# Reordering the setup of the second-layer coefficients: pair columns regrouped by block halves, several fields per PSUM bank, W0 loaded in two pieces, and the accumulation of z rescheduled to follow

A Trainium2 kernel in raw Bass, reviewed for correctness before it was run.

## The reference

~~~python
import numpy as np
import jax
import jax.numpy as jnp
def _softmax(x, axis=-1):
    return jax.nn.softmax(x, axis=axis)
def _gelu(x):
    return jax.nn.gelu(x, approximate=True)
def _silu(x):
    return jax.nn.silu(x)
def _sigmoid(x):
    return jax.nn.sigmoid(x)
def _layernorm(x, axis=-1, eps=1e-05):
    m = jnp.mean(x, axis=axis, keepdims=True)
    v = jnp.var(x, axis=axis, keepdims=True)
    return (x - m) / jnp.sqrt(v + eps)
def _scatter_add(tgt, idx, src, axis=0):
    return tgt.at[idx].add(src)
def _segment_sum(src, seg, n):
    return jax.ops.segment_sum(src, seg, n)
kernel_name = 'mk_rec_standalone_d1_rec_r8_6adf0b'
def setup_inputs(seed: int=0):
    np.random.seed(seed)
    _w = jnp.asarray
    def _rec_inputs():
        import jax
        import jax.numpy as jnp
        _rk = jax.random.key(seed)
        r_x = -0.000611745 + 1.00059 * jax.random.normal(jax.random.fold_in(_rk, 1), (512, 39, 64), jnp.float32)
        return r_x
    r_x = _rec_inputs()
    def _L0_rec_setup():
        import jax, jax.numpy as jnp
        import numpy as np
        B, M, D = (1024, 39, 64)
        H1, H2 = (128, 128)
        def _cin_forward(x, Ws):
            x0 = x
            h = x
            outs = []
            for W in Ws:
                h = jnp.einsum('bid,bjd,ijh->bhd', x0, h, W)
                outs.append(h)
            out = jnp.concatenate(outs, axis=1)
            return out.sum(axis=-1)
        key = jax.random.key(seed)
        kx, k0, k1 = jax.random.split(key, 3)
        x = jax.random.normal(kx, (B, M, D), dtype=jnp.float32)
        W0 = jax.random.uniform(k0, (M, M, H1), minval=-0.05, maxval=0.05, dtype=jnp.float32)
        W1 = jax.random.uniform(k1, (M, H1, H2), minval=-0.05, maxval=0.05, dtype=jnp.float32)
        return {'x': x, 'W0': W0, 'W1': W1}
    _L0_rec_all = _L0_rec_setup()
    _L0_rec_in = {k: v for k, v in _L0_rec_all.items() if k in ('W0', 'W1')}
    del _L0_rec_all
    return {'r_x': r_x, 'L0_rec_W0': _L0_rec_in['W0'], 'L0_rec_W1': _L0_rec_in['W1']}
def reference(r_x, L0_rec_W0, L0_rec_W1):
    import jax
    import jax.numpy as jnp
    def _L0_rec_ref(x, W0, W1):
        import jax, jax.numpy as jnp
        import numpy as np
        B, M, D = (1024, 39, 64)
        H1, H2 = (128, 128)
        def _cin_forward(x, Ws):
            x0 = x
            h = x
            outs = []
            for W in Ws:
                h = jnp.einsum('bid,bjd,ijh->bhd', x0, h, W)
                outs.append(h)
            out = jnp.concatenate(outs, axis=1)
            return out.sum(axis=-1)
        return _cin_forward(x, (W0, W1))
    y = _L0_rec_ref(r_x, L0_rec_W0, L0_rec_W1)
    return y
_drawn_inputs = setup_inputs
def setup_inputs(seed=0):
    import zlib
    import numpy as np
    out = dict(_drawn_inputs(seed))
    spreads = {}
    factors = {}
    for name, (base, spread) in spreads.items():
        noise = np.random.default_rng([zlib.crc32(name.encode()), seed]).standard_normal(out[name].shape)
        drawn = base * np.exp(spread * noise) if base else spread * noise
        out[name] = jnp.asarray(drawn.astype(out[name].dtype))
    for name, factor in factors.items():
        out[name] = (out[name] * factor).astype(out[name].dtype)
    return out
~~~

## The kernel before

This version passed the check below.

~~~python
from contextlib import ExitStack
from itertools import product as every
import concourse.bass as bass
from concourse import mybir
F32 = mybir.dt.float32
ALU = mybir.AluOpType
FIELDS = 39
BLOCKS = {"P": (0, 7), "Q": (7, 7), "S": (14, 7), "p": (21, 6), "q": (27, 6), "s": (33, 6), "A": (0, 20), "B": (21, 18)}
LONE = 20
WINDOWS = ["PQB", "QBS", "BSP", "pqA", "qAs", "Asp"]
WIDE = 32
LISTED = 115
SINGLES = 10
PAIRED = LISTED - SINGLES
def block(name):
    first, n = BLOCKS[name]
    return list(range(first, first + n))
def window(w):
    return [f for name in WINDOWS[w] for f in block(name)]
ROW_W = [f for name in "pqAsp" + "PQBSP" for f in block(name)]
ROW_D = [f for name in "PQS" for f in block(name) + block(name)[:3]] + [f for name in "pqs" for f in block(name) + block(name)[:2]]
D_B = len(ROW_D)
ROW_D += block("B")
D_SINGLES = len(ROW_D)
ROW_D += block("p")[3:] + block("P") + block("Q") + block("p")[:3] + block("s")[3:] + block("S") + block("q") + block("s")[:4]
WINDOW_AT = [44, 51, 58, 0, 6, 12]
D_AT = {"P": 0, "Q": 10, "S": 20, "p": 30, "q": 38, "s": 46}
D_LONE = 26
TRIANGLES = [(0, 10, 0, "P"), (1, 10, 1, "Q"), (2, 10, 2, "S"), (0, 49, 3, "p"), (3, 10, 4, "q"), (3, 58, 5, "s")]
RECTANGLES = [
    (1, 38, 1, "P", 0, 7, "Q", 0, 7), (1, 87, 1, "Q", 0, 4, "S", 0, 7), (2, 87, 2, "Q", 4, 7, "S", 0, 7),
    (2, 38, 2, "S", 0, 7, "P", 0, 7), (0, 70, 3, "s", 0, 6, "p", 0, 6), (0, 106, 3, "p", 0, 3, "q", 0, 3),
    (3, 31, 4, "p", 3, 6, "q", 0, 6), (3, 49, 4, "p", 0, 3, "q", 3, 6), (3, 79, 5, "q", 0, 6, "s", 0, 6)]
LONE_LISTS = [(0, 38, 0, 0, 11), (2, 108, 2, 11, 18)]
PARTS = [[(0, 0, 49), (3, 49, 115)], [(1, 0, 115)], [(2, 0, 115)], [(4, 0, 58), (5, 58, 115)]]
def run_slot(n, m):
    if 2 * m <= n:
        return m * n
    return (n - m) * n + m
def w0_pairs():
    pairs = [(a, b) for a in block("P") + block("Q") + block("S") for b in block("B")]
    for x, y in ("PQ", "QS", "SP", "pq", "qs", "sp"):
        pairs += [(f, g) for f in block(x) for g in block(y)]
    for x in "PQSpqs":
        n = len(block(x))
        pairs += [(block(x)[j], block(x)[j + m]) for m in range(n) for j in range(n - m)]
    return pairs
W0_PAIRS = w0_pairs()
Y_WIDTH = len(W0_PAIRS)
Y_COLUMN = {frozenset(pair): c for c, pair in enumerate(W0_PAIRS)}
assert Y_WIDTH == FIELDS * (FIELDS + 1) // 2
def affine(at, counts):
    zero = (0,) * len(counts)
    start = at(*zero)
    steps = [at(*(zero[:k] + (1,) + zero[k + 1:])) - start if n > 1 else 0 for k, n in enumerate(counts)]
    for index in every(*(range(n) for n in counts)):
        assert at(*index) == start + sum(s * i for s, i in zip(steps, index))
    return start, list(zip(steps, counts))
def cin_kernel(nc: bass.Bass, x_w: bass.AP, x_d: bass.AP, w0: bass.AP, w1: bass.AP, c1: bass.AP, out: bass.AP):
    P, ALL_PAIRS, W_WORDS = x_w.shape
    D_WORDS = x_d.shape[2]
    HID = w1.shape[2]
    PAIRS = 64
    UNIT = 8
    FOUR = 4
    BATCHES = ALL_PAIRS // PAIRS
    UNITS = ALL_PAIRS // UNIT
    FOURS = ALL_PAIRS // FOUR
    B = 2 * PAIRS
    BANK = 512
    PROD = 4 * LISTED
    PRODS, WS, DS = 2, 2, 2
    IN_BATCH = PAIRS // UNIT
    EACH = PAIRED // IN_BATCH
    HALVES = [(0, EACH // 2), (EACH // 2, EACH)]
    REST = LISTED - IN_BATCH * EACH
    REST_HALVES = [(0, EACH // 2), (EACH // 2, REST)]
    WORDS = 56832
    assert B == P == HID == 128 and W_WORDS == len(ROW_W) and D_WORDS == len(ROW_D)
    ctx = ExitStack()
    with ctx:
        def sem(name):
            return ctx.enter_context(nc.semaphore(name))
        arena = ctx.enter_context(nc.sbuf_tensor("arena", [P, WORDS], F32))
        used = [0]
        def take(words):
            at = used[0]
            used[0] += words
            assert used[0] <= WORDS
            return at
        def view(start, *dims, rows=(0, P)):
            ap = [[WORDS, rows[1] - rows[0]]] + [[step, count] for step, count in dims]
            return bass.AP(arena, rows[0] * WORDS + start, ap)
        c0 = take(PAIRED * HID)
        s0 = [take(LISTED * B)]
        prod0 = take(PRODS * UNIT * PROD)
        w_0 = take(WS * UNIT * W_WORDS)
        d_0 = take(DS * UNIT * D_WORDS)
        t_0 = take(EACH * B)
        out_sb0 = take(2 * HID)
        ident0 = take(HID)
        c1_0 = take(SINGLES * HID)
        s0.append(take(LISTED * B))
        y0 = c0
        w1_0 = y0 + FIELDS * Y_WIDTH
        assert prod0 <= w1_0 and w1_0 + FIELDS * HID <= w_0
        z0 = s0[1]
        w0_0, w0_second0 = d_0, w_0
        c1_second0 = d_0 + Y_WIDTH
        assert REST <= EACH and w0_second0 + Y_WIDTH <= d_0 and c1_second0 + SINGLES * HID <= out_sb0
        banks = [ctx.enter_context(nc.psum_tensor(f"stage{i}", [P, BANK], F32)) for i in range(6)]
        out_ps = ctx.enter_context(nc.psum_tensor("out_ps", [P, BANK], F32))
        RING = len(banks)
        z_zeroed = sem("z_zeroed")
        ident_zeroed = sem("ident_zeroed")
        ident_ready = sem("ident_ready")
        w0_loaded = sem("w0_loaded")
        w0_ready = sem("w0_ready")
        w1_loaded = [sem(f"w1_loaded{i}") for i in range(3)]
        c1_loaded = sem("c1_loaded")
        c1_ready = sem("c1_ready")
        z_copied = sem("z_copied")
        z_begun = sem("z_begun")
        z_ready = sem("z_ready")
        filled = sem("filled")
        emptied = sem("emptied")
        w_loaded = [sem(f"w_loaded{i}") for i in range(WS)]
        d_loaded = [sem(f"d_loaded{i}") for i in range(DS)]
        prod_ready = sem("prod_ready")
        singles_ready = sem("singles_ready")
        staged = sem("staged")
        weighed = sem("weighed")
        out_free = sem("out_free")
        out_stored = sem("out_stored")
        W1_PIECES = [(0, 6), (6, 18), (18, FIELDS)]
        Y_PARTS = [(0, Y_WIDTH // 2), (Y_WIDTH // 2, Y_WIDTH)]
        Y_BANKS = FIELDS * len(Y_PARTS)
        Y_BANKS_OF = {x: (block(x)[-1] + 1) * len(Y_PARTS) for x in "PQSpqs"}
        TURNS = [(k, min(FOUR, PAIRED - k)) for k in range(0, PAIRED, FOUR)]
        SETUP_BANKS = Y_BANKS + len(TURNS)
        def filled_through_unit(u):
            return SETUP_BANKS + UNIT // FOUR * (u + 1)
        def emptied_through_four(q):
            return SETUP_BANKS + 2 * (q + 1)
        def y_at(f, a, b):
            return y0 + f * Y_WIDTH + Y_COLUMN[frozenset((a, b))]
        def z_at(column, w, slot, i):
            return z0 + (slot - SINGLES) * B + WIDE * column + window(w).index(i)
        def triangle_runs():
            for column, slot, w, x in TRIANGLES:
                fields = block(x)
                for m in range(len(fields)):
                    for part in WINDOWS[w]:
                        yield column, slot + run_slot(len(fields), m), w, x, fields, m, part
        NOT_MET = {("QS", 1, "Q"), ("QS", 2, "P"), ("SP", 2, "S"), ("sp", 3, "q"), ("pq", 3, "p"), ("pq", 4, "s")}
        block_ = ctx.enter_context(nc.Block())
        @block_.gpsimd
        def _(pool):
            nc.gpsimd.memset(view(z0, (1, PAIRED * B)), 0.0).then_inc(z_zeroed, 1)
            ident = view(ident0, (1, HID))
            nc.gpsimd.memset(ident, 0.0).then_inc(ident_zeroed, 1)
            pool.wait_ge(ident_zeroed, 1)
            nc.gpsimd.affine_select(out=ident, in_=ident, compare_op=ALU.not_equal, fill=1.0, base=0,
                                    pattern=[[-1, HID]], channel_multiplier=1).then_inc(ident_ready, 1)
            pool.wait_ge(z_zeroed, 1)
            def own_term(counts, z, y):
                to, to_axes = affine(z, counts)
                at, axes = affine(y, counts)
                return nc.gpsimd.tensor_copy(view(to, *to_axes), view(at, *axes))
            def within_block(letter):
                for column, slot, w, x, fields, m, part in triangle_runs():
                    if part == x == letter:
                        own_term((len(fields) - m, len(fields)),
                                 lambda j, c: z_at(column, w, slot + j, fields[c]),
                                 lambda j, c: y_at(fields[c], fields[j], fields[j + m]))
            def with_second_block(letter):
                for column, slot, w, x, x0, x1, y, g0, g1 in RECTANGLES:
                    if x != letter:
                        continue
                    f, g, n = block(x)[x0:x1], block(y), g1 - g0
                    for m in range(len(g) - g0):
                        done = own_term((x1 - x0, min(g1, len(g) - m) - g0),
                                        lambda a, b: z_at(column, w, slot + a * n + b, g[g0 + b + m]),
                                        lambda a, b: y_at(f[a], g[g0 + b], g[g0 + b + m]))
                return done
            def with_lone():
                for column, slot, w, b0, b1 in LONE_LISTS:
                    for x, y in ("pp", "pq", "ps", "qq", "qs", "ss"):
                        f = [b for b in block(x) if b0 <= b - 21 < b1]
                        if not f:
                            continue
                        at, i = slot + f[0] - 21 - b0, block(y)
                        if x != y:
                            own_term((len(f), len(i)), lambda j, c: z_at(column, w, at + j, i[c]),
                                     lambda j, c: y_at(LONE, f[j], i[c]))
                            continue
                        for m in range(i[-1] - f[0] + 1):
                            own_term((min(len(f), i[-1] - f[0] + 1 - m),), lambda j: z_at(column, w, at + j, f[j] + m),
                                     lambda j: y_at(LONE, f[j], f[j] + m))
            for letter in "PQSpqs":
                pool.wait_ge(emptied, Y_BANKS_OF[letter])
                within_block(letter)
                if letter == "S":
                    with_lone()
                with_second_block(letter).then_inc(z_copied, 1)
            pool.wait_ge(filled, SETUP_BANKS)
            nc.gpsimd.memset(ident, 0.0).then_inc(out_free, 1)
        @block_.sync
        def _(sp):
            sp.dma_start(view(w0_0, (1, Y_WIDTH)), w0[0]).then_inc(w0_loaded, 16)
            sp.dma_start(view(w0_second0, (1, Y_WIDTH)), w0[1]).then_inc(w0_loaded, 16)
            for i, (f0, f1) in enumerate(W1_PIECES):
                sp.dma_start(view(w1_0 + f0 * HID, (HID, f1 - f0), (1, HID)), w1[:, f0:f1, :])\
                    .then_inc(w1_loaded[i], 16)
            sp.dma_start(view(c1_0, (1, SINGLES * HID)), c1[0]).then_inc(c1_loaded, 16)
            sp.dma_start(view(c1_second0, (1, SINGLES * HID)), c1[1]).then_inc(c1_loaded, 16)
            def load_windows(u):
                if u >= WS:
                    sp.wait_ge(filled, filled_through_unit(u - WS))
                sp.dma_start(view(w_0 + u % WS * UNIT * W_WORDS, (W_WORDS, UNIT), (1, W_WORDS)),
                             x_w[:, u * UNIT:(u + 1) * UNIT, :]).then_inc(w_loaded[u % WS], 16)
            def load_listed(u):
                if u >= DS:
                    sp.wait_ge(prod_ready, u - DS + 1)
                    sp.wait_ge(singles_ready, u - DS + 1)
                sp.dma_start(view(d_0 + u % DS * UNIT * D_WORDS, (D_WORDS, UNIT), (1, D_WORDS)),
                             x_d[:, u * UNIT:(u + 1) * UNIT, :]).then_inc(d_loaded[u % DS], 16)
            sp.wait_ge(w0_ready, 1)
            for u in range(WS):
                load_windows(u)
            sp.wait_ge(filled, Y_BANKS)
            sp.wait_ge(c1_ready, 1)
            for u in range(DS):
                load_listed(u)
            for u in range(DS, UNITS):
                load_listed(u)
                load_windows(u)
        @block_.vector
        def _(dve):
            def add(counts, z, first, second):
                to, to_axes = affine(z, counts)
                a, a_axes = affine(first, counts)
                b, b_axes = affine(second, counts)
                return nc.vector.tensor_tensor(view(to, *to_axes), view(a, *a_axes), view(b, *b_axes), ALU.add)
            def rectangles():
                for column, slot, w, x, x0, x1, y, g0, g1 in RECTANGLES:
                    for part in WINDOWS[w]:
                        if part != y and (x + y, w, part) not in NOT_MET:
                            yield column, slot, w, x + y, block(x)[x0:x1], block(y)[g0:g1], part
            def mixed_of_rectangles(pairs):
                for column, slot, w, xy, f, g, part in rectangles():
                    if xy in pairs:
                        i = block(part)
                        add((len(f), len(g), len(i)), lambda a, b, c: z_at(column, w, slot + a * len(g) + b, i[c]),
                            lambda a, b, c: y_at(f[a], g[b], i[c]), lambda a, b, c: y_at(g[b], f[a], i[c]))
            def own_of_rectangles(pairs, letters):
                for column, slot, w, xy, f, g, part in rectangles():
                    for letter in "pqs" if part == "B" else part:
                        if xy in pairs and letter in letters:
                            i = block(letter)
                            def z(a, b, c):
                                return z_at(column, w, slot + a * len(g) + b, i[c])
                            add((len(f), len(g), len(i)), z, z, lambda a, b, c: y_at(i[c], f[a], g[b]))
            def mixed_of_triangles(x0, part0):
                for column, slot, w, x, fields, m, part in triangle_runs():
                    if x == x0 and part == part0 and m:
                        i = block(part)
                        done = add((len(fields) - m, len(i)), lambda j, c: z_at(column, w, slot + j, i[c]),
                                   lambda j, c: y_at(fields[j], fields[j + m], i[c]),
                                   lambda j, c: y_at(fields[j + m], fields[j], i[c]))
                return done
            def own_of_triangles(x0, part0):
                for column, slot, w, x, fields, m, part in triangle_runs():
                    if x == x0 and part == part0:
                        i = block(part)
                        def z(j, c):
                            return z_at(column, w, slot + j, i[c])
                        add((len(fields) - m, len(i)), z,
                            z if m else lambda j, c: y_at(fields[j], fields[j], i[c]),
                            lambda j, c: y_at(i[c], fields[j], fields[j + m]))
            def own_of_sevens(letter):
                i = block(letter)
                for m in range(7):
                    slot = SINGLES + run_slot(7, m)
                    def z(x, j, c):
                        return z_at(x, x, slot + j, i[c])
                    add((3, 7 - m, len(i)), z, z if m else lambda x, j, c: y_at(7 * x + j, 7 * x + j, i[c]),
                        lambda x, j, c: y_at(i[c], 7 * x + j, 7 * x + j + m))
            def own_of_second_block(xy):
                for column, slot, w, x, x0, x1, y, g0, g1 in RECTANGLES:
                    if x + y == xy:
                        f, g, i, n = block(x)[x0:x1], block(y)[g0:g1], block(y), g1 - g0
                        def z(a, b, c):
                            return z_at(column, w, slot + a * n + b, i[c])
                        done = add((x1 - x0, n, len(i)), z, z, lambda a, b, c: y_at(i[c], f[a], g[b]))
                return done
            def own_of_lone(letter):
                i = block(letter)
                for column, slot, w, b0, b1 in LONE_LISTS:
                    def z(b, c):
                        return z_at(column, w, slot + b, i[c])
                    add((b1 - b0, len(i)), z, z, lambda b, c: y_at(i[c], 21 + b0 + b, LONE))
            def products(u):
                dve.wait_ge(d_loaded[u % DS], 16 * (u // DS + 1))
                if u >= PRODS:
                    dve.wait_ge(filled, filled_through_unit(u - PRODS))
                d, to = d_0 + u % DS * UNIT * D_WORDS, prod0 + u % PRODS * UNIT * PROD
                D, T = (D_WORDS, UNIT), (PROD, UNIT)
                mult = nc.vector.tensor_tensor
                for column, slot, w, x in TRIANGLES:
                    n, at, x_at = len(block(x)), to + column * LISTED + slot, d + D_AT[x]
                    whole = (n + 1) // 2
                    mult(view(at, T, (n, whole), (1, n)), view(x_at, D, (0, whole), (1, n)),
                         view(x_at, D, (1, whole), (1, n)), ALU.mult)
                    if n % 2 == 0:
                        mult(view(at + n * n // 2, T, (1, n // 2)), view(x_at, D, (1, n // 2)),
                             view(x_at + n // 2, D, (1, n // 2)), ALU.mult)
                for column, slot, w, b0, b1 in LONE_LISTS:
                    mult(view(to + column * LISTED + slot, T, (1, b1 - b0)), view(d + D_B + b0, D, (1, b1 - b0)),
                         view(d + D_LONE, D, (0, b1 - b0)), ALU.mult)
                for column, slot, w, x, x0, x1, y, g0, g1 in RECTANGLES:
                    done = mult(view(to + column * LISTED + slot, T, (g1 - g0, x1 - x0), (1, g1 - g0)),
                                view(d + D_AT[x] + x0, D, (1, x1 - x0), (0, g1 - g0)),
                                view(d + D_AT[y] + g0, D, (0, x1 - x0), (1, g1 - g0)), ALU.mult)
                done.then_inc(prod_ready, 1)
            dve.wait_ge(w0_loaded, 32)
            w0_all = view(w0_0, (1, Y_WIDTH))
            nc.vector.tensor_tensor(w0_all, w0_all, view(w0_second0, (1, Y_WIDTH)), ALU.add).then_inc(w0_ready, 1)
            dve.wait_ge(c1_loaded, 32)
            c1_all = view(c1_0, (1, SINGLES * HID))
            nc.vector.tensor_tensor(c1_all, c1_all, view(c1_second0, (1, SINGLES * HID)), ALU.add).then_inc(c1_ready, 1)
            dve.wait_ge(z_zeroed, 1)
            SEVENS = ("PQ", "QS", "SP")
            dve.wait_ge(emptied, Y_BANKS_OF["P"])
            mixed_of_triangles("P", "B")
            mixed_of_triangles("P", "Q").then_inc(z_begun, 1)
            dve.wait_ge(emptied, Y_BANKS_OF["Q"])
            mixed_of_rectangles(("PQ",))
            mixed_of_triangles("Q", "B")
            mixed_of_triangles("Q", "S").then_inc(z_begun, 1)
            dve.wait_ge(z_begun, 1)
            own_of_triangles("P", "Q")
            dve.wait_ge(z_copied, 1)
            own_of_second_block("PQ")
            dve.wait_ge(emptied, Y_BANKS_OF["S"])
            mixed_of_rectangles(("QS", "SP"))
            mixed_of_triangles("S", "B")
            mixed_of_triangles("S", "P").then_inc(z_begun, 1)
            dve.wait_ge(z_begun, 3)
            own_of_rectangles(("PQ",), "S")
            own_of_triangles("Q", "S")
            own_of_triangles("S", "P")
            dve.wait_ge(z_copied, 2)
            own_of_second_block("QS")
            dve.wait_ge(emptied, Y_BANKS_OF["p"])
            own_of_rectangles(SEVENS, "p")
            own_of_sevens("p")
            mixed_of_triangles("p", "q")
            mixed_of_triangles("p", "A").then_inc(z_begun, 1)
            dve.wait_ge(z_begun, 4)
            own_of_triangles("p", "A")
            dve.wait_ge(z_copied, 3)
            own_of_second_block("SP")
            own_of_lone("p")
            dve.wait_ge(emptied, Y_BANKS_OF["q"])
            own_of_rectangles(SEVENS, "q")
            own_of_sevens("q")
            own_of_triangles("p", "q")
            mixed_of_rectangles(("pq",))
            mixed_of_triangles("q", "s")
            mixed_of_triangles("q", "A").then_inc(z_begun, 1)
            dve.wait_ge(z_begun, 5)
            own_of_rectangles(("pq",), "A")
            own_of_triangles("q", "A")
            own_of_lone("q")
            dve.wait_ge(z_copied, 4)
            own_of_second_block("pq")
            dve.wait_ge(emptied, Y_BANKS_OF["s"])
            own_of_rectangles(SEVENS, "s")
            own_of_sevens("s")
            own_of_triangles("q", "s")
            own_of_lone("s")
            mixed_of_rectangles(("qs", "sp"))
            mixed_of_triangles("s", "p")
            mixed_of_triangles("s", "A").then_inc(z_begun, 1)
            dve.wait_ge(z_begun, 6)
            own_of_rectangles(("qs", "sp"), "Ap")
            own_of_triangles("s", "A")
            own_of_triangles("s", "p")
            dve.wait_ge(z_copied, 5)
            own_of_second_block("qs")
            dve.wait_ge(z_copied, 6)
            own_of_second_block("sp").then_inc(z_ready, 1)
            dve.wait_ge(z_ready, 1)
            for u in range(UNITS):
                products(u)
        @block_.scalar
        def _(act):
            def singles(u):
                act.wait_ge(d_loaded[u % DS], 16 * (u // DS + 1))
                nc.scalar.copy(view(prod0 + u % PRODS * UNIT * PROD, (PROD, UNIT), (LISTED, 4), (1, SINGLES)),
                               view(d_0 + u % DS * UNIT * D_WORDS + D_SINGLES, (D_WORDS, UNIT), (SINGLES, 4), (1, SINGLES)))\
                    .then_inc(singles_ready, 1)
            g = 0
            for f in range(FIELDS):
                for a, b in Y_PARTS:
                    act.wait_ge(filled, g + 1)
                    nc.scalar.copy(view(y0 + f * Y_WIDTH + a, (1, b - a)), banks[g % RING][:, 0:b - a]).then_inc(emptied, 1)
                    g += 1
            act.wait_ge(z_ready, 1)
            for u in range(PRODS):
                singles(u)
            for k, n in TURNS:
                act.wait_ge(filled, g + 1)
                nc.scalar.copy(view(c0 + k * HID, (1, n * HID)), banks[g % RING][:, 0:n * HID]).then_inc(emptied, 1)
                g += 1
            def take_out(n):
                act.wait_ge(weighed, IN_ALL * (n + 1) if n < BATCHES - 1 else IN_ALL * n + 1)
                if n >= 1:
                    act.wait_ge(out_stored, 16 * n)
                nc.scalar.copy(view(out_sb0, (1, 2 * HID)), out_ps[:, 0:2 * HID]).then_inc(out_free, 1)
                act.wait_ge(out_free, n + 2)
                act.dma_start(out[n * B:(n + 1) * B, :], view(out_sb0, (1, 2 * HID))).then_inc(out_stored, 16)
            def stage(first, a, b, half):
                if half >= 2:
                    act.wait_ge(weighed, half - 1)
                nc.scalar.copy(view(t_0 + a * B, (1, (b - a) * B)), view(first + a * B, (1, (b - a) * B)))\
                    .then_inc(staged, 1)
            IN_ALL = IN_BATCH * len(HALVES) + len(REST_HALVES)
            for q in range(FOURS):
                n, t = divmod(q * FOUR, PAIRS)
                u, v = q * FOUR // UNIT, t // UNIT
                if n >= 1 and t == 0:
                    act.wait_ge(emptied, emptied_through_four(q - 1))
                if n >= 1 and t % UNIT == 0:
                    for i, (a, b) in enumerate(HALVES):
                        half = (n - 1) * IN_ALL + v * len(HALVES) + i
                        stage(s0[(n - 1) % 2] + (SINGLES + v * EACH) * B, a, b, half)
                act.wait_ge(filled, SETUP_BANKS + q + 1)
                for s in range(2):
                    nc.scalar.copy(view(s0[n % 2] + s * PAIRS + t, (B, LISTED), (1, FOUR)),
                                   banks[2 * (q % 2) + s][:, 0:LISTED * FOUR].rearrange("p (n b) -> p n b", b=FOUR))\
                        .then_inc(emptied, 1)
                if (q + 1) * FOUR % UNIT == 0 and u + PRODS < UNITS:
                    singles(u + PRODS)
                if t == PAIRS - FOUR and n >= 1:
                    (a, b), (_, c) = REST_HALVES
                    half, s_at = n * IN_ALL - len(REST_HALVES), s0[(n - 1) % 2]
                    stage(s_at, a, b, half)
                    act.wait_ge(weighed, half)
                    nc.scalar.copy(view(t_0 + b * B, (1, (SINGLES - b) * B)), view(s_at + b * B, (1, (SINGLES - b) * B)))
                    nc.scalar.copy(view(t_0 + SINGLES * B, (1, (c - SINGLES) * B)),
                                   view(s_at + (SINGLES + IN_BATCH * EACH) * B, (1, (c - SINGLES) * B)))\
                        .then_inc(staged, 1)
                    take_out(n - 1)
            take_out(BATCHES - 1)
            act.wait_ge(out_stored, 16 * BATCHES)
        @block_.tensor
        def _(pe):
            def claim(g):
                if g >= RING:
                    pe.wait_ge(emptied, g - RING + 1)
                return banks[g % RING]
            g = 0
            pe.wait_ge(w0_ready, 1)
            for f in range(FIELDS):
                for i, (f0, _) in enumerate(W1_PIECES):
                    if f == f0:
                        pe.wait_ge(w1_loaded[i], 16)
                for a, b in Y_PARTS:
                    nc.tensor.matmul(claim(g)[:, 0:b - a], view(w1_0 + f * HID, (1, HID)), view(w0_0 + a, (1, b - a)),
                                     start=True, stop=True).then_inc(filled, 1)
                    g += 1
            pe.wait_ge(ident_ready, 1)
            pe.wait_ge(z_ready, 1)
            for k, n in TURNS:
                bank = claim(g)
                for m in range(n):
                    done = nc.tensor.transpose(bank[:, m * HID:(m + 1) * HID], view(z0 + (k + m) * B, (1, B)),
                                               view(ident0, (1, HID)))
                done.then_inc(filled, 1)
                g += 1
            ORDER = [(0, 0), (3, 0), (0, 1), (3, 1), (1, 0), (2, 0)]
            def sum_four(unit_place, half, four_place):
                for r in range(FOUR):
                    t = half * FOUR + r
                    for column, part in ORDER:
                        w, a, b = PARTS[column][part]
                        for s in range(2):
                            rows = (s * P // 2, (s + 1) * P // 2)
                            done = nc.tensor.matmul(
                                banks[2 * four_place + s][WIDE * column:WIDE * (column + 1), 0:LISTED * FOUR]
                                .rearrange("p (n b) -> p b n", b=FOUR)[:, r, a:b],
                                view(w_0 + (unit_place * UNIT + t) * W_WORDS + WINDOW_AT[w], (1, WIDE), rows=rows),
                                view(prod0 + (unit_place * UNIT + t) * PROD + column * LISTED + a, (1, b - a), rows=rows),
                                start=True, stop=True)
                done.then_inc(filled, 1)
            def begin_out():
                nothing = view(ident0, (1, HID))
                nc.tensor.matmul(out_ps[:, 0:2 * HID], nothing, view(ident0, (0, 2), (1, HID)), start=True, stop=False,
                                 skip_group_check=True)
            def weigh(s_at, c_at, single, stop=False):
                return nc.tensor.matmul(out_ps[:, 0:HID] if single else out_ps[:, HID:2 * HID], view(s_at, (1, B)),
                                        view(c_at, (1, HID)), start=False, stop=stop, skip_group_check=True)
            def weigh_staged(v, a, b):
                for k in range(a, b):
                    done = weigh(t_0 + k * B, c0 + k * HID + v * (EACH * HID), False)
                done.then_inc(weighed, 1)
            def weigh_rest(s_at, last_at, a, b):
                for k in range(a, b):
                    if k < SINGLES:
                        done = weigh(s_at + k * B, c1_0 + k * HID, True)
                    else:
                        done = weigh(last_at, c0 + (PAIRED - 1) * HID, False, stop=True)
                return done
            def turn(w_wanted, unit_wanted, banks_wanted, behind):
                for v in range(PRODS):
                    pe.wait_ge(w_loaded[v], w_wanted)
                    pe.wait_ge(prod_ready, unit_wanted)
                    pe.wait_ge(singles_ready, unit_wanted)
                    pe.reg_add(unit_wanted, unit_wanted, 1)
                    for half in range(2):
                        pe.wait_ge(emptied, banks_wanted)
                        pe.reg_add(banks_wanted, banks_wanted, 2)
                        sum_four(v, half, half)
                    behind(v)
                pe.reg_add(w_wanted, w_wanted, 16)
            pe.wait_ge(emptied, SETUP_BANKS)
            with pe.register("w_wanted") as w_wanted, pe.register("unit_wanted") as unit_wanted, \
                    pe.register("banks_wanted") as banks_wanted, pe.register("staged_wanted") as staged_wanted, \
                    pe.register("out_wanted") as out_wanted:
                pe.reg_mov(w_wanted, 16)
                pe.reg_mov(unit_wanted, 1)
                pe.reg_mov(banks_wanted, emptied_through_four(-2))
                pe.reg_mov(staged_wanted, 1)
                pe.reg_mov(out_wanted, 1)
                with pe.Fori(0, IN_BATCH // PRODS):
                    turn(w_wanted, unit_wanted, banks_wanted, lambda v: None)
                pe.wait_ge(c1_ready, 1)
                def staged_half():
                    pe.wait_ge(staged, staged_wanted)
                    pe.reg_add(staged_wanted, staged_wanted, 1)
                with pe.Fori(1, BATCHES):
                    pe.wait_ge(out_free, out_wanted)
                    pe.reg_add(out_wanted, out_wanted, 1)
                    begin_out()
                    with pe.Fori(0, IN_BATCH, PRODS) as first:
                        def weigh_unit(v):
                            for a, b in HALVES:
                                staged_half()
                                weigh_staged(first + v, a, b)
                        turn(w_wanted, unit_wanted, banks_wanted, weigh_unit)
                    for a, b in REST_HALVES:
                        staged_half()
                        weigh_rest(t_0, t_0 + SINGLES * B, a, b).then_inc(weighed, 1)
            s_at = s0[(BATCHES - 1) % 2]
            pe.wait_ge(out_free, BATCHES)
            begin_out()
            pe.wait_ge(emptied, emptied_through_four(FOURS - 1))
            for k in range(IN_BATCH * EACH):
                weigh(s_at + (SINGLES + k) * B, c0 + k * HID, False)
            weigh_rest(s_at, s_at + (LISTED - 1) * B, 0, REST).then_inc(weighed, 1)
def kernel(r_x, L0_rec_W0, L0_rec_W1):
    import numpy as _np
    import concourse.bacc as _bacc
    from concourse import mybir as _mybir
    from concourse.bass_utils import run_bass_kernel_spmd as _run
    x, w0, w1 = (_np.asarray(a) for a in (r_x, L0_rec_W0, L0_rec_W1))
    batch, fields, dim = x.shape
    hid = w0.shape[2]
    f32 = _np.float32
    by_row = x.reshape(batch // 128, 2, 64, fields, dim).transpose(1, 4, 0, 2, 3).reshape(2 * dim, batch // 2, fields)
    lists = _np.zeros((2, hid, Y_WIDTH), f32)
    for c, (f, g) in enumerate(W0_PAIRS):
        lists[0, :, c] = w0[f, g]
        if f != g:
            lists[1, :, c] = w0[g, f]
    c1, met = _np.zeros((2, 128, SINGLES, hid), f32), set()
    for column in range(4):
        w = PARTS[column][0][0]
        for slot in range(SINGLES):
            f = ROW_D[D_SINGLES + column * SINGLES + slot]
            for row, i in enumerate(window(w)):
                if frozenset((f, i)) not in met:
                    met.add(frozenset((f, i)))
                    c1[0, WIDE * column + row, slot] = w0[f, i]
                    if f != i:
                        c1[1, WIDE * column + row, slot] = w0[i, f]
    assert len(met) == fields * (fields + 1) // 2
    laid_out = (("x_w", by_row[:, :, ROW_W]), ("x_d", by_row[:, :, ROW_D]), ("w0", lists),
                ("w1", w1.transpose(1, 0, 2)), ("c1", c1.reshape(2, 128, -1)))
    nc = _bacc.Bacc("TRN2", target_bir_lowering=False, num_devices=1, dynamic_dma_scratch_size=1024)
    arrays, args = {}, []
    for name, a in laid_out:
        a = _np.ascontiguousarray(a)
        arrays[f"in_{name}"] = a
        args.append(nc.dram_tensor(f"in_{name}", a.shape, _mybir.dt.from_np(a.dtype), kind="ExternalInput").ap())
    out_shape = (batch, w0.shape[2] + w1.shape[2])
    args.append(nc.dram_tensor("out", out_shape, _mybir.dt.float32, kind="ExternalOutput").ap())
    cin_kernel(nc, *args)
    r = _run(nc, [arrays], core_ids=[0])
    return r.results[0]["out"]
~~~

## The change

The setup used to compute all 780 pair columns of one field before the next, so the sums into z had to follow field order. The change splits the pair columns into three groups (AA, BB, AB) and computes them in eighteen steps, so the first sums can begin after a few banks. Small groups pack two fields into one PSUM bank. W0 arrives in two pieces, so the AA matmuls can start before the rest of W0 lands. VectorE and GpSimd are rescheduled to consume each step as it becomes available.

~~~diff
--- before.py
+++ after.py
@@ -36,20 +36,22 @@
 def run_slot(n, m):
     if 2 * m <= n:
         return m * n
     return (n - m) * n + m
-def w0_pairs():
-    pairs = [(a, b) for a in block("P") + block("Q") + block("S") for b in block("B")]
-    for x, y in ("PQ", "QS", "SP", "pq", "qs", "sp"):
-        pairs += [(f, g) for f in block(x) for g in block(y)]
-    for x in "PQSpqs":
-        n = len(block(x))
-        pairs += [(block(x)[j], block(x)[j + m]) for m in range(n) for j in range(n - m)]
+def pairs_within(blocks):
+    x, y, z = blocks
+    pairs = [(f, g) for a, b in (x + y, y + z, z + x) for f in block(a) for g in block(b)]
+    for a in blocks:
+        n = len(block(a))
+        pairs += [(block(a)[j], block(a)[j + m]) for m in range(n) for j in range(n - m)]
     return pairs
-W0_PAIRS = w0_pairs()
+GROUPS = {"AA": pairs_within("PQS"), "BB": pairs_within("pqs"), "AB": [(a, b) for a in range(LONE + 1) for b in block("B")]}
+W0_PAIRS = GROUPS["AA"] + GROUPS["BB"] + GROUPS["AB"]
 Y_WIDTH = len(W0_PAIRS)
 Y_COLUMN = {frozenset(pair): c for c, pair in enumerate(W0_PAIRS)}
 assert Y_WIDTH == FIELDS * (FIELDS + 1) // 2
+Y_STEPS = [("AA", x) for x in "PQS"] + [("BB", x) for x in "pqs"] + [("AB", x) for x in "pqs"] \
+    + [("BB", x) for x in "PQS"] + [("AB", x) for x in "PQS"] + [("AA", x) for x in "pqs"]
 def affine(at, counts):
     zero = (0,) * len(counts)
     start = at(*zero)
     steps = [at(*(zero[:k] + (1,) + zero[k + 1:])) - start if n > 1 else 0 for k, n in enumerate(counts)]
@@ -113,9 +115,9 @@
         RING = len(banks)
         z_zeroed = sem("z_zeroed")
         ident_zeroed = sem("ident_zeroed")
         ident_ready = sem("ident_ready")
-        w0_loaded = sem("w0_loaded")
+        w0_loaded = [sem(f"w0_loaded{i}") for i in range(2)]
         w0_ready = sem("w0_ready")
         w1_loaded = [sem(f"w1_loaded{i}") for i in range(3)]
         c1_loaded = sem("c1_loaded")
         c1_ready = sem("c1_ready")
@@ -131,14 +133,19 @@
         staged = sem("staged")
         weighed = sem("weighed")
         out_free = sem("out_free")
         out_stored = sem("out_stored")
-        W1_PIECES = [(0, 6), (6, 18), (18, FIELDS)]
-        Y_PARTS = [(0, Y_WIDTH // 2), (Y_WIDTH // 2, Y_WIDTH)]
-        Y_BANKS = FIELDS * len(Y_PARTS)
-        Y_BANKS_OF = {x: (block(x)[-1] + 1) * len(Y_PARTS) for x in "PQSpqs"}
+        W0_PIECES = [(0, len(GROUPS["AA"])), (len(GROUPS["AA"]), Y_WIDTH)]
+        W1_PIECES = [(0, 7), (7, 21), (21, FIELDS)]
+        Y_BANKS, Y_BANKS_THROUGH = [], {}
+        for group, x in Y_STEPS:
+            at, n = Y_COLUMN[frozenset(GROUPS[group][0])], len(GROUPS[group])
+            together = BANK // n
+            for k in range(0, len(block(x)), together):
+                Y_BANKS.append((at, n, block(x)[k:k + together]))
+            Y_BANKS_THROUGH[group, x] = len(Y_BANKS)
         TURNS = [(k, min(FOUR, PAIRED - k)) for k in range(0, PAIRED, FOUR)]
-        SETUP_BANKS = Y_BANKS + len(TURNS)
+        SETUP_BANKS = len(Y_BANKS) + len(TURNS)
         def filled_through_unit(u):
             return SETUP_BANKS + UNIT // FOUR * (u + 1)
         def emptied_through_four(q):
             return SETUP_BANKS + 2 * (q + 1)
@@ -190,29 +197,38 @@
                         if not f:
                             continue
                         at, i = slot + f[0] - 21 - b0, block(y)
                         if x != y:
-                            own_term((len(f), len(i)), lambda j, c: z_at(column, w, at + j, i[c]),
+                            done = own_term((len(f), len(i)), lambda j, c: z_at(column, w, at + j, i[c]),
                                      lambda j, c: y_at(LONE, f[j], i[c]))
                             continue
                         for m in range(i[-1] - f[0] + 1):
-                            own_term((min(len(f), i[-1] - f[0] + 1 - m),), lambda j: z_at(column, w, at + j, f[j] + m),
+                            done = own_term((min(len(f), i[-1] - f[0] + 1 - m),), lambda j: z_at(column, w, at + j, f[j] + m),
                                      lambda j: y_at(LONE, f[j], f[j] + m))
-            for letter in "PQSpqs":
-                pool.wait_ge(emptied, Y_BANKS_OF[letter])
-                within_block(letter)
-                if letter == "S":
-                    with_lone()
-                with_second_block(letter).then_inc(z_copied, 1)
+                return done
+            for group, letters in (("AA", "PQS"), ("BB", "pqs")):
+                for letter in letters:
+                    pool.wait_ge(emptied, Y_BANKS_THROUGH[group, letter])
+                    within_block(letter)
+                    with_second_block(letter).then_inc(z_copied, 1)
+            pool.wait_ge(emptied, Y_BANKS_THROUGH["BB", "S"])
+            with_lone().then_inc(z_copied, 1)
             pool.wait_ge(filled, SETUP_BANKS)
             nc.gpsimd.memset(ident, 0.0).then_inc(out_free, 1)
         @block_.sync
         def _(sp):
-            sp.dma_start(view(w0_0, (1, Y_WIDTH)), w0[0]).then_inc(w0_loaded, 16)
-            sp.dma_start(view(w0_second0, (1, Y_WIDTH)), w0[1]).then_inc(w0_loaded, 16)
-            for i, (f0, f1) in enumerate(W1_PIECES):
-                sp.dma_start(view(w1_0 + f0 * HID, (HID, f1 - f0), (1, HID)), w1[:, f0:f1, :])\
-                    .then_inc(w1_loaded[i], 16)
+            def load_w0(i):
+                a, b = W0_PIECES[i]
+                sp.dma_start(view(w0_0 + a, (1, b - a)), w0[0][:, a:b]).then_inc(w0_loaded[i], 16)
+                sp.dma_start(view(w0_second0 + a, (1, b - a)), w0[1][:, a:b]).then_inc(w0_loaded[i], 16)
+            def load_w1(i):
+                f0, f1 = W1_PIECES[i]
+                sp.dma_start(view(w1_0 + f0 * HID, (HID, f1 - f0), (1, HID)), w1[:, f0:f1, :]).then_inc(w1_loaded[i], 16)
+            load_w0(0)
+            load_w1(0)
+            load_w1(1)
+            load_w0(1)
+            load_w1(2)
             sp.dma_start(view(c1_0, (1, SINGLES * HID)), c1[0]).then_inc(c1_loaded, 16)
             sp.dma_start(view(c1_second0, (1, SINGLES * HID)), c1[1]).then_inc(c1_loaded, 16)
             def load_windows(u):
                 if u >= WS:
@@ -224,12 +240,12 @@
                     sp.wait_ge(prod_ready, u - DS + 1)
                     sp.wait_ge(singles_ready, u - DS + 1)
                 sp.dma_start(view(d_0 + u % DS * UNIT * D_WORDS, (D_WORDS, UNIT), (1, D_WORDS)),
                              x_d[:, u * UNIT:(u + 1) * UNIT, :]).then_inc(d_loaded[u % DS], 16)
-            sp.wait_ge(w0_ready, 1)
+            sp.wait_ge(w0_ready, len(W0_PIECES))
             for u in range(WS):
                 load_windows(u)
-            sp.wait_ge(filled, Y_BANKS)
+            sp.wait_ge(filled, len(Y_BANKS))
             sp.wait_ge(c1_ready, 1)
             for u in range(DS):
                 load_listed(u)
             for u in range(DS, UNITS):
@@ -246,22 +262,24 @@
                 for column, slot, w, x, x0, x1, y, g0, g1 in RECTANGLES:
                     for part in WINDOWS[w]:
                         if part != y and (x + y, w, part) not in NOT_MET:
                             yield column, slot, w, x + y, block(x)[x0:x1], block(y)[g0:g1], part
-            def mixed_of_rectangles(pairs):
+            def mixed_of_rectangles(pairs, part0):
                 for column, slot, w, xy, f, g, part in rectangles():
-                    if xy in pairs:
+                    if xy in pairs and part == part0:
                         i = block(part)
-                        add((len(f), len(g), len(i)), lambda a, b, c: z_at(column, w, slot + a * len(g) + b, i[c]),
+                        done = add((len(f), len(g), len(i)), lambda a, b, c: z_at(column, w, slot + a * len(g) + b, i[c]),
                             lambda a, b, c: y_at(f[a], g[b], i[c]), lambda a, b, c: y_at(g[b], f[a], i[c]))
+                return done
             def own_of_rectangles(pairs, letters):
                 for column, slot, w, xy, f, g, part in rectangles():
                     for letter in "pqs" if part == "B" else part:
                         if xy in pairs and letter in letters:
                             i = block(letter)
                             def z(a, b, c):
                                 return z_at(column, w, slot + a * len(g) + b, i[c])
-                            add((len(f), len(g), len(i)), z, z, lambda a, b, c: y_at(i[c], f[a], g[b]))
+                            done = add((len(f), len(g), len(i)), z, z, lambda a, b, c: y_at(i[c], f[a], g[b]))
+                return done
             def mixed_of_triangles(x0, part0):
                 for column, slot, w, x, fields, m, part in triangle_runs():
                     if x == x0 and part == part0 and m:
                         i = block(part)
@@ -322,76 +340,79 @@
                     done = mult(view(to + column * LISTED + slot, T, (g1 - g0, x1 - x0), (1, g1 - g0)),
                                 view(d + D_AT[x] + x0, D, (1, x1 - x0), (0, g1 - g0)),
                                 view(d + D_AT[y] + g0, D, (0, x1 - x0), (1, g1 - g0)), ALU.mult)
                 done.then_inc(prod_ready, 1)
-            dve.wait_ge(w0_loaded, 32)
-            w0_all = view(w0_0, (1, Y_WIDTH))
-            nc.vector.tensor_tensor(w0_all, w0_all, view(w0_second0, (1, Y_WIDTH)), ALU.add).then_inc(w0_ready, 1)
+            for i, (a, b) in enumerate(W0_PIECES):
+                dve.wait_ge(w0_loaded[i], 32)
+                piece = view(w0_0 + a, (1, b - a))
+                nc.vector.tensor_tensor(piece, piece, view(w0_second0 + a, (1, b - a)), ALU.add).then_inc(w0_ready, 1)
+            dve.wait_ge(z_zeroed, 1)
+            def y_in(group, x):
+                dve.wait_ge(emptied, Y_BANKS_THROUGH[group, x])
+            y_in("AA", "P")
+            mixed_of_triangles("P", "Q").then_inc(z_begun, 1)
+            y_in("AA", "Q")
+            mixed_of_rectangles(("PQ",), "S")
+            mixed_of_triangles("Q", "S").then_inc(z_begun, 1)
+            dve.wait_ge(z_begun, 1)
+            own_of_triangles("P", "Q")
+            y_in("AA", "S")
+            mixed_of_triangles("S", "P").then_inc(z_begun, 1)
+            dve.wait_ge(z_begun, 2)
+            own_of_rectangles(("PQ",), "S")
+            own_of_triangles("Q", "S")
+            dve.wait_ge(z_begun, 3)
+            own_of_triangles("S", "P")
+            y_in("BB", "p")
+            mixed_of_triangles("p", "q").then_inc(z_begun, 1)
+            y_in("BB", "q")
+            mixed_of_triangles("q", "s").then_inc(z_begun, 1)
+            dve.wait_ge(z_begun, 4)
+            own_of_triangles("p", "q")
+            y_in("BB", "s")
+            mixed_of_rectangles(("qs",), "p")
+            mixed_of_triangles("s", "p").then_inc(z_begun, 1)
+            dve.wait_ge(z_begun, 5)
+            own_of_triangles("q", "s")
+            dve.wait_ge(z_begun, 6)
+            own_of_rectangles(("qs",), "p")
+            own_of_triangles("s", "p")
             dve.wait_ge(c1_loaded, 32)
             c1_all = view(c1_0, (1, SINGLES * HID))
             nc.vector.tensor_tensor(c1_all, c1_all, view(c1_second0, (1, SINGLES * HID)), ALU.add).then_inc(c1_ready, 1)
-            dve.wait_ge(z_zeroed, 1)
-            SEVENS = ("PQ", "QS", "SP")
-            dve.wait_ge(emptied, Y_BANKS_OF["P"])
+            y_in("AB", "p")
+            mixed_of_triangles("p", "A")
+            y_in("AB", "q")
+            mixed_of_rectangles(("pq",), "A")
+            mixed_of_triangles("q", "A")
+            y_in("AB", "s")
+            mixed_of_rectangles(("qs", "sp"), "A")
+            mixed_of_triangles("s", "A").then_inc(z_begun, 1)
+            for i, xy in enumerate(("PQ", "QS", "SP", "pq", "qs", "sp")):
+                dve.wait_ge(z_copied, i + 1)
+                own_of_second_block(xy)
+            y_in("BB", "S")
+            dve.wait_ge(z_begun, 7)
+            own_of_rectangles(("pq", "qs", "sp"), "A")
+            for x in "pqs":
+                own_of_triangles(x, "A")
+            y_in("AB", "P")
             mixed_of_triangles("P", "B")
-            mixed_of_triangles("P", "Q").then_inc(z_begun, 1)
-            dve.wait_ge(emptied, Y_BANKS_OF["Q"])
-            mixed_of_rectangles(("PQ",))
+            y_in("AB", "Q")
+            mixed_of_rectangles(("PQ",), "B")
             mixed_of_triangles("Q", "B")
-            mixed_of_triangles("Q", "S").then_inc(z_begun, 1)
-            dve.wait_ge(z_begun, 1)
-            own_of_triangles("P", "Q")
-            dve.wait_ge(z_copied, 1)
-            own_of_second_block("PQ")
-            dve.wait_ge(emptied, Y_BANKS_OF["S"])
-            mixed_of_rectangles(("QS", "SP"))
-            mixed_of_triangles("S", "B")
-            mixed_of_triangles("S", "P").then_inc(z_begun, 1)
-            dve.wait_ge(z_begun, 3)
-            own_of_rectangles(("PQ",), "S")
-            own_of_triangles("Q", "S")
-            own_of_triangles("S", "P")
-            dve.wait_ge(z_copied, 2)
-            own_of_second_block("QS")
-            dve.wait_ge(emptied, Y_BANKS_OF["p"])
-            own_of_rectangles(SEVENS, "p")
-            own_of_sevens("p")
-            mixed_of_triangles("p", "q")
-            mixed_of_triangles("p", "A").then_inc(z_begun, 1)
-            dve.wait_ge(z_begun, 4)
-            own_of_triangles("p", "A")
-            dve.wait_ge(z_copied, 3)
-            own_of_second_block("SP")
-            own_of_lone("p")
-            dve.wait_ge(emptied, Y_BANKS_OF["q"])
-            own_of_rectangles(SEVENS, "q")
-            own_of_sevens("q")
-            own_of_triangles("p", "q")
-            mixed_of_rectangles(("pq",))
-            mixed_of_triangles("q", "s")
-            mixed_of_triangles("q", "A").then_inc(z_begun, 1)
-            dve.wait_ge(z_begun, 5)
-            own_of_rectangles(("pq",), "A")
-            own_of_triangles("q", "A")
-            own_of_lone("q")
-            dve.wait_ge(z_copied, 4)
-            own_of_second_block("pq")
-            dve.wait_ge(emptied, Y_BANKS_OF["s"])
-            own_of_rectangles(SEVENS, "s")
-            own_of_sevens("s")
-            own_of_triangles("q", "s")
-            own_of_lone("s")
-            mixed_of_rectangles(("qs", "sp"))
-            mixed_of_triangles("s", "p")
-            mixed_of_triangles("s", "A").then_inc(z_begun, 1)
-            dve.wait_ge(z_begun, 6)
-            own_of_rectangles(("qs", "sp"), "Ap")
-            own_of_triangles("s", "A")
-            own_of_triangles("s", "p")
-            dve.wait_ge(z_copied, 5)
-            own_of_second_block("qs")
-            dve.wait_ge(z_copied, 6)
-            own_of_second_block("sp").then_inc(z_ready, 1)
+            y_in("AB", "S")
+            mixed_of_rectangles(("QS", "SP"), "B")
+            mixed_of_triangles("S", "B").then_inc(z_begun, 1)
+            dve.wait_ge(z_copied, 7)
+            for x in "pqs":
+                own_of_lone(x)
+            dve.wait_ge(z_begun, 8)
+            for x in "pqs":
+                y_in("AA", x)
+                own_of_sevens(x)
+                done = own_of_rectangles(("PQ", "QS", "SP"), x)
+            done.then_inc(z_ready, 1)
             dve.wait_ge(z_ready, 1)
             for u in range(UNITS):
                 products(u)
         @block_.scalar
@@ -401,13 +422,13 @@
                 nc.scalar.copy(view(prod0 + u % PRODS * UNIT * PROD, (PROD, UNIT), (LISTED, 4), (1, SINGLES)),
                                view(d_0 + u % DS * UNIT * D_WORDS + D_SINGLES, (D_WORDS, UNIT), (SINGLES, 4), (1, SINGLES)))\
                     .then_inc(singles_ready, 1)
             g = 0
-            for f in range(FIELDS):
-                for a, b in Y_PARTS:
-                    act.wait_ge(filled, g + 1)
-                    nc.scalar.copy(view(y0 + f * Y_WIDTH + a, (1, b - a)), banks[g % RING][:, 0:b - a]).then_inc(emptied, 1)
-                    g += 1
+            for at, n, fields in Y_BANKS:
+                act.wait_ge(filled, g + 1)
+                nc.scalar.copy(view(y0 + fields[0] * Y_WIDTH + at, (Y_WIDTH, len(fields)), (1, n)),
+                               banks[g % RING][:, 0:len(fields) * n].rearrange("p (f n) -> p f n", n=n)).then_inc(emptied, 1)
+                g += 1
             act.wait_ge(z_ready, 1)
             for u in range(PRODS):
                 singles(u)
             for k, n in TURNS:
@@ -462,16 +483,21 @@
                     pe.wait_ge(emptied, g - RING + 1)
                 return banks[g % RING]
             g = 0
             pe.wait_ge(w0_ready, 1)
-            for f in range(FIELDS):
-                for i, (f0, _) in enumerate(W1_PIECES):
-                    if f == f0:
-                        pe.wait_ge(w1_loaded[i], 16)
-                for a, b in Y_PARTS:
-                    nc.tensor.matmul(claim(g)[:, 0:b - a], view(w1_0 + f * HID, (1, HID)), view(w0_0 + a, (1, b - a)),
-                                     start=True, stop=True).then_inc(filled, 1)
-                    g += 1
+            pieces = 0
+            for at, n, fields in Y_BANKS:
+                if at == W0_PIECES[1][0] and fields[0] == BLOCKS["p"][0]:
+                    pe.wait_ge(w0_ready, len(W0_PIECES))
+                while pieces < len(W1_PIECES) and W1_PIECES[pieces][0] <= fields[-1]:
+                    pe.wait_ge(w1_loaded[pieces], 16)
+                    pieces += 1
+                bank = claim(g)
+                for k, f in enumerate(fields):
+                    done = nc.tensor.matmul(bank[:, k * n:(k + 1) * n], view(w1_0 + f * HID, (1, HID)),
+                                            view(w0_0 + at, (1, n)), start=True, stop=True)
+                done.then_inc(filled, 1)
+                g += 1
             pe.wait_ge(ident_ready, 1)
             pe.wait_ge(z_ready, 1)
             for k, n in TURNS:
                 bank = claim(g)
~~~

## The check

The check is the build for the chip, then a run in the instruction-level simulator with its race detector on. The run must end, and the outputs must be finite and agree with the reference within bounds. The ways it can end:

A. it passes
B. a data race: two accesses to the same memory (SBUF, PSUM or DRAM) that nothing orders, a PSUM bank conflict among them
C. a semaphore race: a wait that different increments can meet, or an increment or clear that is not ordered with a wait and can change what the wait sees
D. deadlock or hang: instructions wait on each other for ever, whether the build finds the cycle, the simulator stops, or the run times out
E. NaN or inf turns up in an output or on the way
F. wrong values: finite, but they differ from the reference by more than the check allows
G. a read of memory that was never written or still holds another tile's data, or an access out of bounds
H. the build refuses the kernel: no space, an operand or instruction that the hardware rules do not allow, or a check of the builder such as low-precision accumulation
I. the chip stops the program with an error

## The review, before the run

**y before use.** This is the riskiest part, since every sum now waits on a step instead of a field. The group sizes are AA 231, BB 171 and AB 378, which total 780. `BANK // n` gives 2, 2 and 1 fields per bank. `Y_BANKS_THROUGH` is then:
- AA P/Q/S: 4, 8, 12
- BB p/q/s: 15, 18, 21
- AB p/q/s: 27, 33, 39
- BB P/Q/S: 43, 47, 51
- AB P/Q/S: 58, 65, 72
- AA p/q/s: 75, 78, 81

All eighteen (group, block) steps are present. The reads check out against these counts:
- `mixed_of_rectangles(("PQ",), "S")` reads y(P,{Q,S}) and y(Q,{P,S}), and runs after AA Q.
- `own_of_triangles("S", "P")` reads y(P,{S,S}), ready since AA P, and, for m = 0, y(S,{S,P}), ready since AA S.
- `own_of_rectangles(("pq", "qs", "sp"), "A")` reads y(A,{p,q}) and its like, and follows `y_in("BB", "S")`.
- `own_of_lone` reads y(pqs,{b,20}), ready at 39.
- `own_of_sevens(x)` needs AA x and, for m = 0, AB P/Q/S; both have been waited for.
- On GpSimd, `with_lone` reads y(20,{b,b'}) and waits for BB S (51). The block copies wait for their own AA or BB step.

**Coverage.** The old and new call lists contain the same terms:
- twelve mixed triangles;
- mixed rectangles PQ(S,B), QS/SP(B), pq(A), qs(p,A), sp(A);
- own terms for the same sets, six second blocks, three lone letters and three sevens.

`own_of_rectangles(("qs",), "p")` plus the later "A" call replaces the old "Ap" call. No term is lost or doubled.

**VectorE read-after-write on z.** The Trainium skill's VectorE page says the pipeline drain does not make a same-engine read-after-write safe, so `z_begun` must cover each case. Increments 1 to 6 follow PQ, QS, SP, pq, qs, sp. Increment 7 follows `mixed_of_triangles("s", "A")` and 8 follows `mixed_of_triangles("S", "B")`. Each read-modify-write waits for the matching count. For example, the PQ/S rectangle is written before increment 2 and read after `wait_ge(z_begun, 2)`. The runs with m = 0 write z directly and do not read it.

**GpSimd to VectorE.** `z_copied` reaches 6 in the order PQ, QS, SP, pq, qs, sp, which matches the `enumerate` loop. The lone copies make 7, and VectorE waits for 7 before `own_of_lone`. `z_ready` therefore also covers GpSimd's reads of y, before c0, s0[0] and prod0 reuse that space.

**Access patterns.** `affine` asserts linearity at build. The order inside each rectangle, triangle run and the AB table is unchanged. The P, Q and S triangles remain adjacent at 28 columns each, so the x axis in `own_of_sevens` still has one step.

**PSUM.** Two matmuls per bank write 462 or 342 columns, within 512. Each has `start=True, stop=True` on disjoint columns. Per the Trainium skill's PSUM page, a starting matmul clears only the written bits of the bank and keeps the data, so the first field survives. Only the last matmul increments `filled`, as the transposes already did. ACT's 3-D copy out has matching shapes, including the one-field banks. `claim(g)` still waits for the bank to be emptied.

**W0 and W1 pieces.** Each `w0_loaded[i]` gets 2 × 16 and is waited at 32. PE waits `w0_ready` 1 for AA, then 2 at the first bank with `at == 231` and field 21, which is the first BB bank. SP waits 2 before overwriting `w0_second0`, and `filled` 81 before overwriting `w0_0`. The W1 pieces start at 0, 7 and 21, and the `while` loop waits for each before its first field.

**Counts downstream.** `SETUP_BANKS` is 81 + 27 = 108, and every later threshold derives from it. PE waits for `emptied` 108 before the main loop, so the ring phase does not matter.

**Deadlock.** PE and ACT depend on VectorE only through `w0_ready` until z is done. VectorE and GpSimd wait on `emptied`, on DMAs, on their own earlier increments and forward on each other. Moving `c1_ready` later only delays SP's listed loads, which also wait for `filled` 81.

**Least trusted place.** The long VectorE sequence with its hand-numbered `z_begun`, `z_copied` and `y_in` waits; traced, it closes. Sums are the same fp32 pairs, so numerics do not move.

Chances: A 91%, B 3%, C 1%, D 1%, E 0.5%, F 2%, G 0.5%, H 1%, I 0%.

Forecast: A

## The result

The version passed the check. It also gave the right result on a Trainium2 chip.

## An earlier try

An earlier version of this change failed with a semaphore race:

~~~text
SemaphoreRace: DVE (I-356) waits for semaphore $103 w0_loaded >= 32, which can be met by SP (I-187) (incremented it to 16), SP (I-188) (incremented it to 32) and also by SP (I-191) (incremented it to 48), SP (I-192) (incremented it to 64): on hardware the wait may pass after either.
~~~

From that version to this one:

~~~diff
--- before.py
+++ after.py
@@ -116,7 +116,7 @@
         z_zeroed = sem("z_zeroed")
         ident_zeroed = sem("ident_zeroed")
         ident_ready = sem("ident_ready")
-        w0_loaded = sem("w0_loaded")
+        w0_loaded = [sem(f"w0_loaded{i}") for i in range(2)]
         w0_ready = sem("w0_ready")
         w1_loaded = [sem(f"w1_loaded{i}") for i in range(3)]
         c1_loaded = sem("c1_loaded")
@@ -216,16 +216,17 @@
             nc.gpsimd.memset(ident, 0.0).then_inc(out_free, 1)
         @block_.sync
         def _(sp):
-            def load_w0(a, b):
-                sp.dma_start(view(w0_0 + a, (1, b - a)), w0[0][:, a:b]).then_inc(w0_loaded, 16)
-                sp.dma_start(view(w0_second0 + a, (1, b - a)), w0[1][:, a:b]).then_inc(w0_loaded, 16)
+            def load_w0(i):
+                a, b = W0_PIECES[i]
+                sp.dma_start(view(w0_0 + a, (1, b - a)), w0[0][:, a:b]).then_inc(w0_loaded[i], 16)
+                sp.dma_start(view(w0_second0 + a, (1, b - a)), w0[1][:, a:b]).then_inc(w0_loaded[i], 16)
             def load_w1(i):
                 f0, f1 = W1_PIECES[i]
                 sp.dma_start(view(w1_0 + f0 * HID, (HID, f1 - f0), (1, HID)), w1[:, f0:f1, :]).then_inc(w1_loaded[i], 16)
-            load_w0(*W0_PIECES[0])
+            load_w0(0)
             load_w1(0)
             load_w1(1)
-            load_w0(*W0_PIECES[1])
+            load_w0(1)
             load_w1(2)
             sp.dma_start(view(c1_0, (1, SINGLES * HID)), c1[0]).then_inc(c1_loaded, 16)
             sp.dma_start(view(c1_second0, (1, SINGLES * HID)), c1[1]).then_inc(c1_loaded, 16)
@@ -341,7 +342,7 @@
                                 view(d + D_AT[y] + g0, D, (0, x1 - x0), (1, g1 - g0)), ALU.mult)
                 done.then_inc(prod_ready, 1)
             for i, (a, b) in enumerate(W0_PIECES):
-                dve.wait_ge(w0_loaded, 32 * (i + 1))
+                dve.wait_ge(w0_loaded[i], 32)
                 piece = view(w0_0 + a, (1, b - a))
                 nc.vector.tensor_tensor(piece, piece, view(w0_second0 + a, (1, b - a)), ALU.add).then_inc(w0_ready, 1)
             dve.wait_ge(z_zeroed, 1)
~~~

## Why

**W0 in two pieces, which the earlier try decides.** The earlier version sent all four W0 DMAs to one `w0_loaded` and waited for 32 and then 64. The tool refused it: the wait for 32 "can be met by SP (I-187) (incremented it to 16), SP (I-188) (incremented it to 32) and also by" the two DMAs of the second piece. All four could be in flight together, so a count of 32 did not say which piece had landed.

The Trainium skill's page "DMA: Bandwidth & Descriptors" gives the reason: up to 16 engines of one DMA finish independently, and two DMAs in flight on one semaphore can fill each other's count. VectorE could then have added a piece that was not fully loaded.

The passing version has `w0_loaded = [sem(f"w0_loaded{i}") for i in range(2)]` and `dve.wait_ge(w0_loaded[i], 32)`. Each semaphore receives exactly 2 × 16, so 32 means both of its DMAs are complete. In the version before the change one semaphore was enough, because its only two DMAs totalled the 32 waited for. `c1_loaded` still has that form.

`w0_ready` can stay shared across the pieces. Both its increments come from VectorE, in program order, and PE waits for 1 and then 2. The second wait falls at the first bank with `at == W0_PIECES[1][0]` and field 21, which is the first BB bank.

**Two fields in one bank.** `together = BANK // n` gives 2 for 231 and for 171 columns, and 1 for 378. Three BB fields would need 513 columns, one too many for the bank. The two matmuls write disjoint columns, and a start clears written bits rather than data, so the first field survives the second `start=True`. `done.then_inc(filled, 1)` stands after the inner loop, one increment per bank. An increment per matmul would have let ScalarE copy a half-filled bank and shifted every later threshold (not run).

**y before it is summed.** `y_in(group, x)` waits for the `emptied` count after that step. The counts run from 4 for AA P to 81 for AA s. `own_of_rectangles(("pq", "qs", "sp"), "A")` reads y of the A fields over BB pairs and stands after `y_in("BB", "S")`, a count of 51. Placed before that wait, it could have read y that ScalarE had not yet written (not run).

**z read back on VectorE.** `z_begun` now reaches 8. Increment 7 closes the mixed sums over A, and increment 8 those over B. Each own sum that reads those bytes stands after the matching wait.

**Copies by GpSimd.** `z_copied` now reaches 7, because `with_lone()` moved to the end and got an increment of its own. `own_of_lone` waits for 7. At 6 the lone copies would not have been covered (not run).

**Memory used again.** The last `y_in("AA", x)` waits for 81, every bank of y. `z_ready` therefore also stands for the end of all matmuls that read W1 from the space of `prod0`.

The evidence does not settle which of the `z_begun` and `y_in` waits are strictly needed, since no run with one removed is shown. It also says nothing of the time saved.

## On a chip

The version also gave the right result on a Trainium2 chip, so little is left open here. That one result does not show that every arrival order of the DMAs and engines was met; this rests on the printed result and nothing else shown.

## The review in hindsight

The forecast was right. The step that decided it was the count of banks per step, 4 up to 81, checked against the y that each sum reads, together with the `z_begun` and `z_copied` numbers.

On the place where the earlier try failed, the review wrote "Each `w0_loaded[i]` gets 2 × 16 and is waited at 32". That is the property that removes the race. It gave the totals but not the reason that a semaphore per piece is needed: with one shared semaphore the totals would also have added up, to 64.

One sentence is loose: VectorE and GpSimd are said to wait "forward on each other". Of these two only VectorE waits directly for the other, through `z_zeroed` and `z_copied`. GpSimd waits for its own memsets, for `emptied` and, after its last copy into z, for `filled`, so the conclusion stands.

## What to carry to other kernels

When one load is split into pieces that are in flight together and waited for separately, give each piece its own semaphore. A partial count on a semaphore shared by DMAs in flight does not say which of them has landed, even where the totals agree. Here `w0_ready` could stay shared because both its increments come from VectorE's own instructions, in program order, and not from DMAs. When several results share a PSUM bank, check that they fit the bank and that only the last write signals it full.
